# A change to a kernel

A Trainium2 kernel in raw Bass. Each change is traced through the code before it is run; then its result is given, and at the end why.

## The inputs

The reference program's inputs, by name, type and shape:

~~~text
x: float32 [1250, 512]
src: int32 [41250]
dst: int32 [41250]
node_vec1: float32 [1250, 1]
L0_gnn_f_w1: float32 [64, 16]
L0_gnn_f_b1: float32 [16]
L0_gnn_f_w2: float32 [16, 16]
L0_gnn_f_b2: float32 [16]
L0_gnn_s1_w: float32 [4, 16, 512]
L0_gnn_s1_b: float32 [4, 512]
L0_gnn_b1_w: float32 [4, 16, 512]
L0_gnn_b1_b: float32 [4, 512]
L0_gnn_wq: float32 [4, 512, 512]
L0_gnn_bq: float32 [4, 512]
L0_gnn_wk: float32 [4, 512, 512]
L0_gnn_bk: float32 [4, 512]
L0_gnn_wv: float32 [4, 512, 512]
L0_gnn_bv: float32 [4, 512]
L0_gnn_wo: float32 [4, 512, 512]
L0_gnn_bo: float32 [4, 512]
L0_gnn_s2_w: float32 [4, 16, 512]
L0_gnn_s2_b: float32 [4, 512]
L0_gnn_b2_w: float32 [4, 16, 512]
L0_gnn_b2_b: float32 [4, 512]
L0_gnn_m_w1: float32 [4, 512, 512]
L0_gnn_m_b1: float32 [4, 512]
L0_gnn_m_w2: float32 [4, 512, 512]
L0_gnn_m_b2: float32 [4, 512]
L0_mix_Wqkv: float32 [512, 1536]
L0_mix_bqkv: float32 [1536]
L0_mix_Pmat: float32 [64, 256]
L0_mix_Wproj: float32 [512, 512]
L0_mix_bproj: float32 [512]
L0_mix_W1: float32 [512, 1024]
L0_mix_b1: float32 [1024]
L0_mix_W2: float32 [1024, 512]
L0_mix_b2: float32 [512]
L0_mix_g1: float32 [512]
L0_mix_be1: float32 [512]
L0_mix_g2: float32 [512]
L0_mix_be2: float32 [512]
L0_ffn_gate_w: float32 [512, 16]
L0_ffn_gate_b: float32 [16]
L0_ffn_shared_w1: float32 [512, 768]
L0_ffn_shared_b1: float32 [768]
L0_ffn_shared_w2: float32 [384, 512]
L0_ffn_shared_b2: float32 [512]
L0_ffn_shared_act: float32 [5]
L0_ffn_expert_w1: float32 [16, 512, 768]
L0_ffn_expert_b1: float32 [16, 768]
L0_ffn_expert_w2: float32 [16, 384, 512]
L0_ffn_expert_b2: float32 [16, 512]
L0_ffn_expert_act: float32 [16, 5]
~~~

## The kernel

This version passes the check below. Parts that the changes do not touch are left out, as marked.

~~~python
from contextlib import ExitStack
import concourse.bass as bass
from concourse import mybir
F32 = mybir.dt.float32
F16 = mybir.dt.float16
I32 = mybir.dt.int32
U32 = mybir.dt.uint32
ALU = mybir.AluOpType
ACT = mybir.ActivationFunctionType
AX = mybir.AxisListType
ENG = mybir.EngineType
ds = bass.ds
N = 1250
D = 512
P = 125
NT = N // P
KC = D // 128
EPS = 1e-5
NOT_AN_EDGE = -1e30
BANK = 512
SPANS = [(0, 500), (500, 500), (1000, 250)]
GNN_LAYERS = 4
GNN_HEADS = 4
COND = 16
FREQ = 32
E_EDGES = 41250
EDGE_TILES = 8
EDGE_GROUPS = -(-E_EDGES // (128 * EDGE_TILES))
MIX_HEADS = 8
MIX_DH = 64
MIX_F = 256
MIX_H = 1024
# ... lines 33 to 38 stand in the diff
        self.count, self.seen = 0, {}
    def did(self, ins):
        ins.then_inc(self.sem, 1)
        self.count += 1
        return (self.sem, self.count)
    def need(self, *done):
        for d in done:
            if d is None:
                continue
            sem, value = d
            if self.seen.get(sem.name, 0) < value:
                self.eng.wait_ge(sem, value)
                self.seen[sem.name] = value
class Core:
    def __init__(self, nc, ctx):
        self.nc = nc
        mk = lambda name: ctx.enter_context(nc.semaphore(name))
        self.pe = Queue(nc.tensor, mk("pe_done"))
        self.dve = Queue(nc.vector, mk("dve_done"))
# ... lines 58 to 64 stand in the diff
        self.first = min(s.num for s in sems)
        self.last = max(s.num for s in sems)
# ... lines 67 to 88 stand in the diff
        self.dma_count = [0] * len(self.dma_sems)
        self.next_dma = 0
        self.bank_free = [None] * 8
        self.next_bank = 0
    def bank(self):
        b = self.next_bank
        self.next_bank = (b + 1) % 8
        self.pe.need(self.bank_free[b])
        return b
def build(nc, a, out):
    with ExitStack() as ctx:
        core = Core(nc, ctx)
        psum = ctx.enter_context(nc.psum_tensor("psum", [128, 8 * BANK], F32))
        ident = ctx.enter_context(nc.sbuf_tensor("ident", [128, 128], F32))
        xn_dram = nc.dram_tensor("xn_scratch", [N, D], F32)
        gnn_dram = nc.dram_tensor("gnn_scratch", [N, D], F32)
        sum_dram = nc.dram_tensor("sum_scratch", [N, D], F32)
        flag_dram = nc.dram_tensor("flag_scratch", [EDGE_GROUPS, NT], I32)
        core.psum, core.ident = psum, ident
        m = core.pool.did(nc.gpsimd.memset(ident[:], 0.0))
        core.pool.need(m)
        core.pool.did(nc.gpsimd.affine_select(out=ident[:], in_=ident[:], compare_op=ALU.not_equal, fill=1.0,
                                              base=0, pattern=[[-1, 128]], channel_multiplier=1))
        core.restart()
        with nc.sbuf_tensor("ln_count", [P, NT, N], F32) as ln_count:
            edge_counts(nc, core, a["src"], a["dst"], flag_dram, ln_count)
            gnn(nc, core, a, ln_count, xn_dram, gnn_dram)
        performer(nc, core, a, xn_dram, gnn_dram, sum_dram)
        moe(nc, core, a, sum_dram, out)
        core.restart()
def rows_view(dram):
    return dram[:, :].rearrange("(t p) d -> p t d", p=P)
def layer_norm_rows(nc, core, x, out, stat, mv, rstd, after=(), out_free=()):
    dve, act = core.dve, core.act
    for t in range(NT):
        dve.need(*after)
        s = dve.did(nc.vector.bn_stats(stat[:, t, :], x[:, t, :]))
    dve.need(s)
    for t in range(NT):
        s = dve.did(nc.vector.bn_aggr(mv[:, t, :], stat[:, t, :]))
    dve.need(s)
    s = dve.did(nc.vector.tensor_scalar(rstd[:, 0:NT], mv[:, :, 1], EPS, None, ALU.add))
    act.need(s)
    s = act.did(nc.scalar.activation(rstd[:, NT:2 * NT], rstd[:, 0:NT], ACT.Sqrt))
    dve.need(s)
    s = dve.did(nc.vector.reciprocal(rstd[:, 0:NT], rstd[:, NT:2 * NT]))
    dve.need(s, *out_free)
    return [dve.did(nc.vector.tensor_scalar(out[:, t, :], x[:, t, :], mv[:, t, 0:1], rstd[:, t:t + 1],
                                            ALU.subtract, ALU.mult)) for t in range(NT)]
def turn_tile(nc, core, src, n_chunks, done, width=128):
    pe = core.pe
    pe.need(done)
    b = core.bank()
    for c in range(n_chunks):
        ins = nc.tensor.transpose(core.psum[0:width, b * BANK + c * P:b * BANK + (c + 1) * P],
                                  src[:, c * width:(c + 1) * width], core.ident[0:P, 0:P])
    return b, pe.did(ins)
def turned(core, b, rows=128, n=KC):
    return core.psum[0:rows, b * BANK:b * BANK + n * P].rearrange("p (c n) -> p c n", n=P)
def rows_to_cols(nc, core, rows, cols, ready, free=()):
    out = []
    for t in range(NT):
        b, s = turn_tile(nc, core, rows[:, t, :], KC, ready[t])
        q = core.act if t % 2 else core.dve
        q.need(s, *free)
        dst = cols[:, :, t * P:(t + 1) * P]
        ins = nc.scalar.copy(dst, turned(core, b)) if t % 2 else nc.vector.tensor_copy(dst, turned(core, b))
        core.bank_free[b] = q.did(ins)
        out.append(core.bank_free[b])
    return out
def cols_product(nc, core, w, x, n_out, k_chunks, ready, evacuate):
    pe = core.pe
    for start, width in SPANS:
# ... lines 162 to 174 left out
        acc = core.psum[0:P, b * BANK:b * BANK + D]
        for k in range(k_chunks):
            ins = nc.tensor.matmul(acc, x(k, t * P, P), w(k), start=(k == 0), stop=(k == k_chunks - 1))
        core.bank_free[b] = evacuate(t, acc, pe.did(ins))
def edge_counts(nc, core, src, dst, flag_dram, ln_count):
    pe, dve, act, pool = core.pe, core.dve, core.act, core.pool
    T, G = EDGE_TILES, EDGE_GROUPS
# ... lines 182 to 184 left out
    psum = core.psum
    with ExitStack() as ctx:
        sb = lambda name, shape, dt=F32: ctx.enter_context(nc.sbuf_tensor(name, shape, dt))
        ends_i = sb("ends_i", [128, 2, G, T], I32)
        ends = sb("ends", [128, 2, G, T])
        low = sb("low", [128, G, T])
        iota = sb("iota", [128, N], F16)
        edge_of = sb("block_starts", [G, 2, NT])
        cur = sb("cur", [128, 2, T])
# ... lines 194 to 203 left out
        fill = dve.did(nc.vector.memset(ends_i[:], -1))
        z = dve.did(nc.vector.memset(zeros[:], 0.0))
        it = pool.did(nc.gpsimd.iota(iota[:], [[1, N]], base=0, channel_multiplier=0,
                                     allow_small_or_imprecise_dtypes=True))
# ... lines 208 to 211 left out
        got = []
# ... lines 213 to 249 left out
        with nc.Fori(0, NT) as j:
# ... lines 251 to 255 left out
            with nc.Fori(0, G) as g:
# ... lines 257 to 259 left out
                with nc.If(flag == 1):
# ... lines 261 to 268 left out
                    nc.vector.wait_ge(pe.sem, 1)
                    nc.vector.sem_clear(range(core.first, core.first + 2))
# ... lines 271 to 297 left out
def gnn(nc, core, a, ln_count, xn_dram, gnn_dram):
    pe, dve, act, pool = core.pe, core.dve, core.act, core.pool
    psum = core.psum
    H = GNN_HEADS
    Q_SCALE = float(128) ** -0.5
    with ExitStack() as ctx:
        sb = lambda name, shape, dt=F32: ctx.enter_context(nc.sbuf_tensor(name, shape, dt))
# ... lines 305 to 315 left out
        stat = sb("g_stat", [P, NT, 6])
        mv = sb("g_mv", [P, NT, 2])
        rstd = sb("g_rstd", [P, 2 * NT])
# ... lines 319 to 327 left out
        hidden = q_cols[0:COND, 3, :]
        gate = k_cols[0:COND, 0, :]
# ... lines 330 to 335 left out
        ones = dve.did(nc.vector.memset(cond[:], 1.0))
# ... lines 337 to 340 left out
        got_x = core.load(x[:], a["x"].rearrange("(t p) d -> p t d", p=P))
# ... lines 342 to 359 left out
        for n, (start, width) in enumerate(SPANS):
# ... lines 361 to 368 left out
        dve.need((act.sem, act.count))
# ... lines 370 to 372 left out
        for n, (start, width) in enumerate(SPANS):
# ... lines 374 to 380 left out
        done = layer_norm_rows(nc, core, x, x, stat, mv, rstd, after=(got_x,))
# ... lines 382 to 387 left out
        def conditioned_norm(which, got, x_free_rows):
# ... lines 389 to 413 left out
            return (act.sem, act.count)
# ... lines 415 to 418 left out
        with nc.Fori(0, GNN_LAYERS) as layer:
# ... lines 420 to 449 left out
            q_done, pe_q = (act.sem, act.count), (pe.sem, pe.count)
# ... lines 451 to 453 left out
            k_done, pe_k = (dve.sem, dve.count), (pe.sem, pe.count)
# ... lines 455 to 457 left out
            v_done, pe_v = (dve.sem, dve.count), (pe.sem, pe.count)
# ... lines 459 to 556 left out
            o_done = (act.sem, act.count)
# ... lines 558 to 564 left out
            dve.need((dve.sem, dve.count))
            y_ready = conditioned_norm(1, got_c, None)
            pool.need(got_b2, y_ready, (dve.sem, dve.count))
# ... lines 568 to 578 left out
            h_done = (act.sem, act.count)
# ... lines 580 to 584 left out
def performer(nc, core, a, xn_dram, gnn_dram, sum_dram):
    pe, dve, act, pool = core.pe, core.dve, core.act, core.pool
    psum = core.psum
    H, DH, F = MIX_HEADS, MIX_DH, MIX_F
    K_SUM_SMALL = 1e-6 * 16.0
    with ExitStack() as ctx:
        sb = lambda name, shape, dt=F32: ctx.enter_context(nc.sbuf_tensor(name, shape, dt))
        x = sb("p_x", [P, NT, D])
        h_rows = sb("p_h_rows", [P, NT, D])
        cols = sb("p_cols", [128, KC, N])
# ... lines 595 to 605 left out
        b1 = sb("p_b1", [128, MIX_H // 128])
        stat = sb("p_stat", [P, NT, 6])
        mv = sb("p_mv", [P, NT, 2])
        rstd = sb("p_rstd", [P, 2 * NT])
        mx = sb("p_mx", [P, 8])
        rden = sb("p_rden", [P, 4])
        got_x = core.load(x[:], rows_view(xn_dram))
# ... lines 613 to 618 left out
        got_b1 = core.load(b1[:, :], cvec(a["L0_mix_b1"]))
# ... lines 620 to 636 left out
        ready = norm_to_cols(0, (got_x,))
# ... lines 638 to 650 left out
        one = dve.did(nc.vector.memset(v_rows[:, :, :, DH:DH + 1], 1.0))
# ... lines 652 to 655 left out
        qkv_done = [(act.sem, act.count), (dve.sem, dve.count)]
        w1_view = a["L0_mix_W1"].rearrange("(c p) o -> p c o", p=128)
        w2_view = a["L0_mix_W2"].rearrange("(c p) o -> p c o", p=128)
        pe_qkv = (pe.sem, pe.count)
        got_w1 = [core.load(w[0][:], w1_view[:, :, 0:D], pe_qkv), core.load(w[1][:], w1_view[:, :, D:2 * D], pe_qkv)]
# ... lines 661 to 679 left out
        core.next_bank = 0
# ... lines 681 to 707 left out
        core.bank_free[6], core.bank_free[7] = free_acc[6], free_acc[7]
# ... lines 709 to 712 left out
        for n in range(len(work) + 2 * LAG):
# ... lines 714 to 724 left out
            if n >= LAG + 1 and n - LAG - 1 < len(work):
# ... lines 726 to 729 left out
                for half in range(2):
                    ins = nc.tensor.matmul(psum[0:P, b * BANK:b * BANK + DH + 1], qf_cols[:, m % 2, half, :],
# ... lines 732 to 743 left out
        for t in range(NT):
            x_b = pool.did(nc.gpsimd.tensor_tensor(x[:, t, :], x[:, t, :], bias_rows[:, 1, :], ALU.add))
        rows_to_cols(nc, core, h_rows, cols, tile_done)
        c_done = [(act.sem, act.count), (dve.sem, dve.count)]
        def add_to_x(t, acc, s):
            dve.need(s, x_b)
            return dve.did(nc.vector.tensor_tensor(x[:, t, :], x[:, t, :], acc, ALU.add))
        rows_product(nc, core, cs, lambda k: w[3][:, k, :], KC, (*c_done, got_wp), add_to_x)
        proj_done = (pe.sem, pe.count)
        got_w2 = [core.load(w[2][:], w2_view[:, 0:KC, :], proj_done), core.load(w[3][:], w2_view[:, KC:2 * KC, :], proj_done)]
        ready = norm_to_cols(1, ((dve.sem, dve.count),))
        pool.need(ready, (dve.sem, dve.count))
        for t in range(NT):
            x_b = pool.did(nc.gpsimd.tensor_tensor(x[:, t, :], x[:, t, :], bias_rows[:, 2, :], ALU.add))
        def to_hidden(o, start, width, acc, s):
            act.need(s)
            dst = q_cols if o < KC else k_cols
            return act.did(nc.scalar.activation(dst[:, o % KC, start:start + width], acc, ACT.Gelu,
                                                bias=b1[:, o:o + 1]))
        cols_product(nc, core, lambda k, o: w[o // KC][:, k, (o % KC) * 128:(o % KC + 1) * 128], cs, 2 * KC, KC,
                     (ready, *got_w1), to_hidden)
        h_done = (act.sem, act.count)
        cols_read = (pe.sem, pe.count)
        h2 = v_rows[:, :, :, :].rearrange("p t h d -> p (t h d)")[:, 0:NT * D].rearrange("p (t d) -> p t d", d=D)
        got_g = core.load(h_rows[:], rows_view(gnn_dram), cols_read)
        got_i = core.load(h2, a["x"].rearrange("(t p) d -> p t d", p=P), cols_read)
        pool.need(got_g, got_i)
        for t in range(NT):
            other = pool.did(nc.gpsimd.tensor_tensor(h_rows[:, t, :], h_rows[:, t, :], h2[:, t, :], ALU.add))
        pool.need(other, x_b)
        for t in range(NT):
            x_b = pool.did(nc.gpsimd.tensor_tensor(x[:, t, :], x[:, t, :], h_rows[:, t, :], ALU.add))
        rows_product(nc, core, lambda k, s0, n: (q_cols if k < KC else k_cols)[:, k % KC, s0:s0 + n],
                     lambda k: w[2 + k // KC][:, k % KC, :], 2 * KC, (h_done, *got_w2), add_to_x)
        core.load(rows_view(sum_dram), x[:], (dve.sem, dve.count))
        core.restart()
# ... lines 780 to 905 stand in the diff
                for c in range(IC):
                    g_, u_, sg = (scratch[n % 2][:, i, 0:width] for i in range(3))
                    banks = []
                    for half in range(2):
# ... lines 910 to 919 stand in the diff
                    for half, dst in enumerate((g_, u_)):
                        b, s = banks[half]
                        act.need(s)
# ... lines 923 to 960 stand in the diff
        'L0_gnn_wv', 'L0_gnn_bv', 'L0_gnn_wo', 'L0_gnn_bo', 'L0_gnn_s2_w', 'L0_gnn_s2_b', 'L0_gnn_b2_w',
        'L0_gnn_b2_b', 'L0_gnn_m_w1', 'L0_gnn_m_b1', 'L0_gnn_m_w2', 'L0_gnn_m_b2', 'L0_mix_Wqkv', 'L0_mix_bqkv',
        'L0_mix_Pmat', 'L0_mix_Wproj', 'L0_mix_bproj', 'L0_mix_W1', 'L0_mix_b1', 'L0_mix_W2', 'L0_mix_b2',
        'L0_mix_g1', 'L0_mix_be1', 'L0_mix_g2', 'L0_mix_be2', 'L0_ffn_gate_w', 'L0_ffn_gate_b',
        'L0_ffn_shared_w1', 'L0_ffn_shared_b1', 'L0_ffn_shared_w2', 'L0_ffn_shared_b2', 'L0_ffn_shared_act',
        'L0_ffn_expert_w1', 'L0_ffn_expert_b1', 'L0_ffn_expert_w2', 'L0_ffn_expert_b2', 'L0_ffn_expert_act']
def kernel(**inputs):
    import numpy as _np
    import concourse.bacc as _bacc
    from concourse import mybir as _mybir
    from concourse.bass_utils import run_bass_kernel_spmd as _run
    nc = _bacc.Bacc("TRN2", target_bir_lowering=False, num_devices=1)
    arrays, aps = {}, {}
    for name in _INS:
        v = _np.ascontiguousarray(inputs[name])
        arrays[f"in_{name}"] = v
        aps[name] = nc.dram_tensor(f"in_{name}", v.shape, _mybir.dt.from_np(v.dtype), kind="ExternalInput").ap()
    out = nc.dram_tensor("out_0", (N, D), F32, kind="ExternalOutput").ap()
# ... lines 979 to 981 left out
~~~

## The check

Each version is built for the chip and then run in the instruction-level simulator with its race detector on. The run must end, and the outputs must be finite and agree with the reference within bounds. A version can fail by a data race, a semaphore race, a deadlock, NaN or inf, wrong values, a read of memory that it has not written, or a refusal by the build. The simulator fills memory that was never written with NaN and refuses most reads of bytes that still belong to an earlier tile. The race detector takes semaphore waits and drains, with what follows from them, as order. Queue order serves between TensorE's matmuls and transposes, except in the row-tile case below; on another engine it does not order a compute instruction's write after an earlier compute instruction's read, whatever the distance. It also counts as data races, when nothing orders them, two engines on one PSUM bank and 32-partition quadrant, reads included; two matmuls from different row tiles of one tiling mode into one bank and quadrant; and two Pool instructions in which different Q7 cores both read or both write the same 16 partitions, the cores being counted from each operand's start partition. A wait on an engine's compute instruction covers its earlier compute instructions. Most reads of SBUF or PSUM bytes last written under another tensor's name are refused, padding included.

## Change 1, to the kernel above

~~~diff
--- before.py
+++ after.py
@@ -33,6 +33,12 @@
 EXPERTS = 16
 FFN_I = 384
 IC = FFN_I // 128
+SLOT_TILES = (2 * N + EXPERTS * 127) // 128
+SLOT_UNROLL = 4
+SLOT_ROUNDS = -(-SLOT_TILES // SLOT_UNROLL)
+SLOT_TILES_PADDED = SLOT_UNROLL * SLOT_ROUNDS + 2
+HW_DMAS, SW_DMAS = 24, 8
+ROUND = 1.5 * 2.0 ** 23
 class Queue:
     def __init__(self, eng, sem):
         self.eng, self.sem = eng, sem
@@ -58,7 +64,7 @@
         self.act = Queue(nc.scalar, mk("act_done"))
         self.pool = Queue(nc.gpsimd, mk("pool_done"))
         self.sp = Queue(nc.sync, mk("sp_unused"))
-        self.dma_sems = [mk(f"dma_done{i}") for i in range(24)]
+        self.dma_sems = [mk(f"dma_done{i}") for i in range(HW_DMAS)]
         self.cleared = mk("group_cleared")
         self.queues = [self.pe, self.dve, self.act, self.pool, self.sp]
         sems = [q.sem for q in self.queues] + self.dma_sems + [self.cleared]
@@ -67,22 +73,40 @@
         assert self.last - self.first == len(sems) - 1
         self.dma_count = [0] * len(self.dma_sems)
         self.next_dma = 0
+        self.sw_sems = [mk(f"pool_dma_done{i}") for i in range(SW_DMAS)]
+        self.sw_count, self.next_sw_dma = [0] * SW_DMAS, 0
         self.bank_free = [None] * 8
         self.next_bank = 0
     def load(self, out, in_, *after, by=None):
         q = by or self.sp
         q.need(*after)
         n = self.next_dma
-        self.next_dma = (n + 1) % len(self.dma_sems)
+        self.next_dma = (n + 1) % HW_DMAS
         if self.dma_count[n]:
             q.need((self.dma_sems[n], 16 * self.dma_count[n]))
         q.eng.dma_start(out, in_, allow_slow_non_contiguous=True).then_inc(self.dma_sems[n], 16)
         self.dma_count[n] += 1
         return (self.dma_sems[n], 16 * self.dma_count[n])
+    def indirect(self, dram, sbuf, index, scatter):
+        n = self.next_sw_dma
+        self.next_sw_dma = (n + 1) % SW_DMAS
+        if self.sw_count[n]:
+            self.pool.need((self.sw_sems[n], 16 * self.sw_count[n]))
+        at = bass.IndirectOffsetOnAxis(ap=index, axis=0)
+        if scatter:
+            ins = self.nc.gpsimd.indirect_dma_start(out=dram, out_offset=at, in_=sbuf, in_offset=None)
+        else:
+            ins = self.nc.gpsimd.indirect_dma_start(out=sbuf, out_offset=None, in_=dram, in_offset=at)
+        ins.then_inc(self.sw_sems[n], 16)
+        self.sw_count[n] += 1
+        return (self.sw_sems[n], 16 * self.sw_count[n])
     def restart(self):
         for n, c in enumerate(self.dma_count):
             if c:
                 self.sp.need((self.dma_sems[n], 16 * c))
+        for n, c in enumerate(self.sw_count):
+            if c:
+                self.sp.need((self.sw_sems[n], 16 * c))
         self.nc.all_engine_barrier(sems_to_clear=range(self.first, self.last + 1))
         for q in self.queues:
             q.count, q.seen = 0, {}
@@ -780,126 +804,242 @@
 def moe(nc, core, a, sum_dram, out):
     pe, dve, act, pool = core.pe, core.dve, core.act, core.pool
     psum = core.psum
+    S = SLOT_TILES_PADDED
+    xf_dram = nc.dram_tensor("normed_rows", [N, D], F32)
+    slot_dram = nc.dram_tensor("slot_nodes", [S * 128, 1], I32)
+    expert_dram = nc.dram_tensor("slot_experts", [S, 1], I32)
+    param_dram = nc.dram_tensor("swiglu_params", [EXPERTS + 1, 8], F32)
+    y_dram = nc.dram_tensor("slot_outputs", [SLOT_UNROLL * SLOT_ROUNDS * 128, D], F32)
     with ExitStack() as ctx:
         sb = lambda name, shape, dt=F32: ctx.enter_context(nc.sbuf_tensor(name, shape, dt))
         x = sb("m_x", [P, NT, D])
-        n_rows = sb("m_n_rows", [P, NT, D])
-        cols = sb("m_cols", [128, KC, N])
-        w1 = sb("m_w1", [128, KC, 2 * FFN_I])
-        w2 = sb("m_w2", [128, IC, D])
-        hidden = sb("m_hidden", [128, IC, N])
-        scratch = [sb(f"m_scratch{i}", [128, 3, 500]) for i in range(2)]
-        gate_w = sb("m_gate_w", [128, KC, EXPERTS])
-        gate_b = sb("m_gate_b", [P, EXPERTS])
-        cw = sb("m_cw", [P, NT, EXPERTS + 1])
-        cw_cur = sb("m_cw_cur", [P, NT])
-        cw_cols = sb("m_cw_cols", [EXPERTS, N])
-        b2 = sb("m_b2", [EXPERTS, D])
-        shared_b2 = sb("m_shared_b2", [P, D])
-        b1 = sb("m_b1", [128, 2, IC])
-        actp = sb("m_act", [128, 5])
-        clamp = sb("m_clamp", [128, 4])
-        stat = sb("m_stat", [P, NT, 6])
-        mv = sb("m_mv", [P, NT, 2])
-        rstd = sb("m_rstd", [P, 2 * NT])
-        logit = sb("m_logit", [P, NT, EXPERTS])
-        top = sb("m_top", [P, NT, 8])
-        top_i = sb("m_top_i", [P, NT, 8], U32)
-        top_f = sb("m_top_f", [P, NT, 2])
-        small = sb("m_small", [P, NT, 4])
-        lane = sb("m_lane", [P, EXPERTS])
-        pick = sb("m_pick", [P, 2, EXPERTS])
-        got_x = core.load(x[:], rows_view(sum_dram))
-        got = [core.load(gate_w[:], a["L0_ffn_gate_w"].rearrange("(c p) e -> p c e", p=128)),
-               core.load(gate_b[:], a["L0_ffn_gate_b"].partition_broadcast(P)),
-               core.load(b2[:], a["L0_ffn_expert_b2"]),
-               core.load(shared_b2[:], a["L0_ffn_shared_b2"].partition_broadcast(P))]
-        ln = pool.did(nc.gpsimd.iota(lane[:], [[1, EXPERTS]], base=0, channel_multiplier=0,
-                                     allow_small_or_imprecise_dtypes=True))
-        done = layer_norm_rows(nc, core, x, n_rows, stat, mv, rstd, after=(got_x,))
-        rows_to_cols(nc, core, n_rows, cols, done)
-        ready = [(act.sem, act.count), (dve.sem, dve.count)]
-        pe.need(*ready, *got)
-        dve.need(*got, ln)
-        for t in range(NT):
+        weight = sb("m_weight", [P, NT, 2])
+        pos = sb("m_pos", [P, 2 * NT], U32)
+        slot_node = sb("m_slot_node", [128, S], U32)
+        slot_rows_x = sb("m_slot_rows_x", [128, S, D])
+        slot_expert = sb("m_slot_expert", [1, S], I32)
+        with ExitStack() as first:
+            sb1 = lambda name, shape, dt=F32: first.enter_context(nc.sbuf_tensor(name, shape, dt))
+            n_rows = sb1("m_n_rows", [P, NT, D])
+            cols = sb1("m_cols", [128, KC, N])
+            w1 = sb1("m_w1", [128, KC, 2 * FFN_I])
+            w2 = sb1("m_w2", [128, IC, D])
+            hidden = sb1("m_hidden", [128, IC, N])
+            scratch = [sb1(f"m_scratch{i}", [128, 3, 500]) for i in range(2)]
+            gate_w = sb1("m_gate_w", [128, KC, EXPERTS])
+            gate_b = sb1("m_gate_b", [P, EXPERTS])
+            cw = sb1("m_cw", [P, NT, EXPERTS])
+            cw_cols = sb1("m_cw_cols", [EXPERTS, N])
+            b2 = sb1("m_b2", [EXPERTS, D])
+            shared_b2 = sb1("m_shared_b2", [P, D])
+            b1 = sb1("m_b1", [128, 2, IC])
+            shared_prm = sb1("m_shared_prm", [128, 8])
+            stat = sb1("m_stat", [P, NT, 6])
+            mv = sb1("m_mv", [P, NT, 2])
+            rstd = sb1("m_rstd", [P, 2 * NT])
+            logit = sb1("m_logit", [P, NT, EXPERTS])
+            top = sb1("m_top", [P, NT, 8])
+            top_i = sb1("m_top_i", [P, NT, 8], U32)
+            top_f = sb1("m_top_f", [P, NT, 2])
+            small = sb1("m_small", [P, NT, 4])
+            lane = sb1("m_lane", [P, EXPERTS])
+            node_id = sb1("m_node_id", [P, NT], I32)
+            zero_slots = sb1("m_zero_slots", [S, 128], I32)
+            slot_rows_i = sb1("m_slot_rows_i", [S, 128], I32)
+            slot_rows = sb1("m_slot_rows", [S, 128])
+            pick = sb1("m_pick", [P, 2, NT, EXPERTS])
+            member = sb1("m_member", [P, NT, EXPERTS])
+            before = sb1("m_before", [P, P])
+            ones = sb1("m_ones", [P, P])
+            start_of = sb1("m_start_of", [P, NT + 1, EXPERTS])
+            place = sb1("m_place", [P, NT, EXPERTS])
+            total = sb1("m_total", [P, EXPERTS])
+            tiles_of = sb1("m_tiles_of", [P, 3, EXPERTS])
+            pos_f = sb1("m_pos_f", [P, 2, NT])
+            slot_id = sb1("m_slot_id", [S, 1])
+            passed = sb1("m_passed", [S, EXPERTS])
+            expert_f = sb1("m_expert_f", [S, 1])
+            expert_i = sb1("m_expert_i", [S, 1], I32)
+            prm = sb1("m_prm", [EXPERTS + 1, 8])
+            raw = sb1("m_raw", [EXPERTS + 1, 2])
+            got_x = core.load(x[:], rows_view(sum_dram))
+            got_a = [core.load(prm[0:EXPERTS, 0:5], a["L0_ffn_expert_act"]),
+                     core.load(prm[EXPERTS:EXPERTS + 1, 0:5], a["L0_ffn_shared_act"].rearrange("(a n) -> a n", a=1))]
+            got = [core.load(gate_w[:], a["L0_ffn_gate_w"].rearrange("(c p) e -> p c e", p=128)),
+                   core.load(gate_b[:], a["L0_ffn_gate_b"].partition_broadcast(P)),
+                   core.load(b2[:], a["L0_ffn_expert_b2"]),
+                   core.load(shared_b2[:], a["L0_ffn_shared_b2"].partition_broadcast(P))]
+            got_w1 = core.load(w1[:], a["L0_ffn_shared_w1"].rearrange("(c p) o -> p c o", p=128))
+            got_w2 = core.load(w2[:], a["L0_ffn_shared_w2"].rearrange("(c p) o -> p c o", p=128))
+            got_b1 = [core.load(b1[:, n, :], a["L0_ffn_shared_b1"].rearrange("(c p n) -> p n c", p=128, n=2)[:, n, :])
+                      for n in range(2)]
+            pool.did(nc.gpsimd.iota(lane[:], [[1, EXPERTS]], base=0, channel_multiplier=0,
+                                    allow_small_or_imprecise_dtypes=True))
+            pool.did(nc.gpsimd.iota(slot_id[:], [[0, 1]], base=0, channel_multiplier=1,
+                                    allow_small_or_imprecise_dtypes=True))
+            s = pool.did(nc.gpsimd.iota(node_id[:], [[P, NT]], base=0, channel_multiplier=1))
+            pool.did(nc.gpsimd.memset(ones[:], 1.0))
+            pool.did(nc.gpsimd.memset(zero_slots[:], 0))
+            s = pool.did(nc.gpsimd.memset(before[:], 1.0))
+            pool.need(s)
+            consts = pool.did(nc.gpsimd.affine_select(out=before[:], in_=before[:], compare_op=ALU.is_gt, fill=0.0,
+                                                      base=0, pattern=[[1, P]], channel_multiplier=-1))
+            zeroed = core.load(slot_dram[:, :].rearrange("(s p) a -> s (p a)", p=128), zero_slots[:], consts)
+            dve.need(*got_a)
+            s = dve.did(nc.vector.scalar_tensor_tensor(raw[:], prm[:, 3:5], -1.0, prm[:, 3:5], ALU.mult, ALU.max))
+            act.need(s)
+            s = act.did(nc.scalar.activation(raw[:], raw[:], ACT.Exp, scale=-1.0))
+            act.need(s)
+            s = act.did(nc.scalar.activation(raw[:], raw[:], ACT.Ln, bias=1.0))
+            dve.need(s)
+            s = dve.did(nc.vector.scalar_tensor_tensor(prm[:, 3:5], prm[:, 3:5], 0.0, raw[:], ALU.max, ALU.add))
+            dve.need(s)
+            dve.did(nc.vector.tensor_scalar(prm[:, 5:7], prm[:, 3:5], -1.0, None, ALU.mult))
+            s = dve.did(nc.vector.memset(prm[:, 7:8], 0.0))
+            s = core.load(param_dram[:, :], prm[:], s)
+            got_prm = core.load(shared_prm[:], param_dram[EXPERTS, :].partition_broadcast(128), s)
+            done = layer_norm_rows(nc, core, x, n_rows, stat, mv, rstd, after=(got_x,))
+            xf_stored = core.load(rows_view(xf_dram), n_rows[:], done[-1])
+            rows_to_cols(nc, core, n_rows, cols, done)
+            ready = [(act.sem, act.count), (dve.sem, dve.count)]
+            pe.need(*ready, *got)
+            dve.need(*got, consts)
+            for t in range(NT):
+                b = core.bank()
+                for k in range(KC):
+                    ins = nc.tensor.matmul(psum[0:P, b * BANK:b * BANK + EXPERTS], cols[:, k, t * P:(t + 1) * P],
+                                           gate_w[:, k, :], start=(k == 0), stop=(k == KC - 1))
+                s = pe.did(ins)
+                dve.need(s)
+                core.bank_free[b] = s = dve.did(nc.vector.tensor_tensor(
+                    logit[:, t, :], psum[0:P, b * BANK:b * BANK + EXPERTS], gate_b[:, :], ALU.add))
+            dve.need(s)
+            s = dve.did(nc.vector.tensor_reduce(small[:, :, 0], logit[:], AX.X, ALU.max))
+            dve.need(s)
+            s = dve.did(nc.vector.tensor_scalar(small[:, :, 0], small[:, :, 0], -1.0, None, ALU.mult))
+            act.need(s)
+            for t in range(NT):
+                s = act.did(nc.scalar.activation(logit[:, t, :], logit[:, t, :], ACT.Exp, bias=small[:, t, 0:1],
+                                                 accum_out=small[:, t, 1:2]))
+            dve.need(s)
+            s = dve.did(nc.vector.reciprocal(small[:, :, 2], small[:, :, 1]))
+            dve.need(s)
+            for t in range(NT):
+                s = dve.did(nc.vector.tensor_scalar(logit[:, t, :], logit[:, t, :], small[:, t, 2:3], None, ALU.mult))
+            dve.need(s)
+            for t in range(NT):
+                s = dve.did(nc.vector.max(top[:, t, :], logit[:, t, :]))
+            dve.need(s)
+            for t in range(NT):
+                s = dve.did(nc.vector.max_index(top_i[:, t, :], top[:, t, :], logit[:, t, :]))
+            dve.need(s)
+            s = dve.did(nc.vector.tensor_copy(top_f[:], top_i[:, :, 0:2]))
+            s = dve.did(nc.vector.tensor_tensor(small[:, :, 0], top[:, :, 0], top[:, :, 1], ALU.add))
+            dve.need(s)
+            s = dve.did(nc.vector.reciprocal(small[:, :, 1], small[:, :, 0]))
+            dve.need(s)
+            for n in range(2):
+                s = dve.did(nc.vector.tensor_tensor(weight[:, :, n], top[:, :, n], small[:, :, 1], ALU.mult))
+            dve.need(s)
+            for t in range(NT):
+                for n in range(2):
+                    s = dve.did(nc.vector.tensor_scalar(pick[:, n, t, :], lane[:, :], top_f[:, t, n:n + 1], None,
+                                                        ALU.is_equal))
+            dve.need(s)
+            s = dve.did(nc.vector.tensor_tensor(member[:], pick[:, 0], pick[:, 1], ALU.add))
+            flat = lambda v: v.rearrange("p t e -> p (t e)")
+            pe.need(s, consts)
+            b_rank, b_tot = core.bank(), core.bank()
+            bank = lambda b, n=NT * EXPERTS, p=P: psum[0:p, b * BANK:b * BANK + n]
+            nc.tensor.matmul(bank(b_rank), before[:, :], flat(member[:]), start=True, stop=True)
+            s = pe.did(nc.tensor.matmul(bank(b_tot), ones[:, :], flat(member[:]), start=True, stop=True))
+            dve.need(s)
+            s = dve.did(nc.vector.tensor_reduce(total[:], bank(b_tot).rearrange("p (t e) -> p e t", e=EXPERTS), AX.X,
+                                                ALU.add))
+            dve.need(s)
+            s = dve.did(nc.vector.tensor_scalar(tiles_of[:, 0, :], total[:], 1.0 / 128, 127.0 / 256, ALU.mult, ALU.add))
+            dve.need(s)
+            s = dve.did(nc.vector.tensor_scalar(tiles_of[:, 0, :], tiles_of[:, 0, :], ROUND, None, ALU.add))
+            dve.need(s)
+            s = dve.did(nc.vector.tensor_scalar(tiles_of[:, 0, :], tiles_of[:, 0, :], -ROUND, None, ALU.add))
+            dve.need(s)
+            s = dve.did(nc.vector.tensor_copy(tiles_of[:, 1, :], tiles_of[:, 0, :]))
+            dve.need(s)
+            cur, step = 1, 1
+            while step < EXPERTS:
+                other = 3 - cur
+                dve.did(nc.vector.tensor_copy(tiles_of[:, other, 0:step], tiles_of[:, cur, 0:step]))
+                s = dve.did(nc.vector.tensor_tensor(tiles_of[:, other, step:], tiles_of[:, cur, step:],
+                                                    tiles_of[:, cur, 0:EXPERTS - step], ALU.add))
+                dve.need(s)
+                cur, step = other, 2 * step
+            ends = tiles_of[:, cur, :]
+            s = dve.did(nc.vector.tensor_tensor(start_of[:, 0, :], ends, tiles_of[:, 0, :], ALU.subtract))
+            s2 = dve.did(nc.vector.tensor_scalar(passed[:], tiles_of[0:S, cur, :], slot_id[:, 0:1], None, ALU.is_le))
+            dve.need(s, s2)
+            s = dve.did(nc.vector.tensor_scalar(start_of[:, 0, :], start_of[:, 0, :], 128.0, None, ALU.mult))
+            s2 = dve.did(nc.vector.tensor_reduce(expert_f[:], passed[:], AX.X, ALU.add))
+            dve.need(s, s2)
+            s2 = dve.did(nc.vector.tensor_scalar(expert_i[:], expert_f[:], float(EXPERTS - 1), None, ALU.min))
+            s2 = core.load(expert_dram[:, :], expert_i[:], s2)
+            got_e = core.load(slot_expert[:], expert_dram[:, :].rearrange("s a -> (s a)").rearrange(
+                "(a s) -> a s", a=1), s2)
+            for t in range(NT):
+                s = dve.did(nc.vector.tensor_tensor(start_of[:, t + 1, :], start_of[:, t, :],
+                                                    psum[0:P, b_tot * BANK + t * EXPERTS:b_tot * BANK + (t + 1) * EXPERTS],
+                                                    ALU.add))
+                dve.need(s)
+            s = dve.did(nc.vector.tensor_tensor(flat(place[:]), bank(b_rank), flat(start_of[:, 0:NT, :]), ALU.add))
+            core.bank_free[b_rank] = core.bank_free[b_tot] = s
+            dve.need(s)
+            for n in range(2):
+                s = dve.did(nc.vector.tensor_tensor(member[:], place[:], pick[:, n], ALU.mult))
+                dve.need(s)
+                s = dve.did(nc.vector.tensor_reduce(pos_f[:, n, :], member[:], AX.X, ALU.add))
+                dve.need(s)
+            s = dve.did(nc.vector.tensor_copy(pos[:, :], pos_f[:].rearrange("p n t -> p (n t)")))
+            pool.need(s, zeroed)
+            scattered = []
+            for n in range(2):
+                for t in range(NT):
+                    i = n * NT + t
+                    scattered.append(core.indirect(slot_dram[:, :], node_id[:, t:t + 1], pos[:, i:i + 1], scatter=True))
+            got_s = core.load(slot_rows_i[:], slot_dram[:, :].rearrange("(s p) a -> s (p a)", p=128), *scattered)
+            dve.need(got_s)
+            s = dve.did(nc.vector.tensor_copy(slot_rows[:], slot_rows_i[:]))
+            pe.need(s)
             b = core.bank()
-            for k in range(KC):
-                ins = nc.tensor.matmul(psum[0:P, b * BANK:b * BANK + EXPERTS], cols[:, k, t * P:(t + 1) * P],
-                                       gate_w[:, k, :], start=(k == 0), stop=(k == KC - 1))
-            s = pe.did(ins)
-            dve.need(s)
-            core.bank_free[b] = s = dve.did(nc.vector.tensor_tensor(
-                logit[:, t, :], psum[0:P, b * BANK:b * BANK + EXPERTS], gate_b[:, :], ALU.add))
-        dve.need(s)
-        s = dve.did(nc.vector.tensor_reduce(small[:, :, 0], logit[:], AX.X, ALU.max))
-        dve.need(s)
-        s = dve.did(nc.vector.tensor_scalar(small[:, :, 0], small[:, :, 0], -1.0, None, ALU.mult))
-        act.need(s)
-        for t in range(NT):
-            s = act.did(nc.scalar.activation(logit[:, t, :], logit[:, t, :], ACT.Exp, bias=small[:, t, 0:1],
-                                             accum_out=small[:, t, 1:2]))
-        dve.need(s)
-        s = dve.did(nc.vector.reciprocal(small[:, :, 2], small[:, :, 1]))
-        dve.need(s)
-        for t in range(NT):
-            s = dve.did(nc.vector.tensor_scalar(logit[:, t, :], logit[:, t, :], small[:, t, 2:3], None, ALU.mult))
-        dve.need(s)
-        for t in range(NT):
-            s = dve.did(nc.vector.max(top[:, t, :], logit[:, t, :]))
-        dve.need(s)
-        for t in range(NT):
-            s = dve.did(nc.vector.max_index(top_i[:, t, :], top[:, t, :], logit[:, t, :]))
-        dve.need(s)
-        dve.did(nc.vector.tensor_copy(top_f[:], top_i[:, :, 0:2]))
-        s = dve.did(nc.vector.tensor_tensor(small[:, :, 0], top[:, :, 0], top[:, :, 1], ALU.add))
-        dve.need(s)
-        s = dve.did(nc.vector.reciprocal(small[:, :, 1], small[:, :, 0]))
-        dve.need(s)
-        for n in range(2):
-            s = dve.did(nc.vector.tensor_tensor(small[:, :, 2 + n], top[:, :, n], small[:, :, 1], ALU.mult))
-        s = dve.did(nc.vector.memset(cw[:, :, EXPERTS], 1.0))
-        dve.need(s)
-        for t in range(NT):
-            for n in range(2):
-                s = dve.did(nc.vector.tensor_scalar(pick[:, n, :], lane[:, :], top_f[:, t, n:n + 1],
-                                                    small[:, t, 2 + n:3 + n], ALU.is_equal, ALU.mult))
-            dve.need(s)
-            s = dve.did(nc.vector.tensor_tensor(cw[:, t, 0:EXPERTS], pick[:, 0, :], pick[:, 1, :], ALU.add))
-            b, s2 = turn_tile(nc, core, cw[:, t, 0:EXPERTS], 1, s, width=EXPERTS)
-            dve.need(s2)
-            core.bank_free[b] = s = dve.did(nc.vector.tensor_copy(cw_cols[:, t * P:(t + 1) * P],
-                                                                  psum[0:EXPERTS, b * BANK:b * BANK + P]))
-        pool.need(*got, done[-1])
-        for t in range(NT):
-            x_b = pool.did(nc.gpsimd.tensor_tensor(x[:, t, :], x[:, t, :], shared_b2[:, :], ALU.add))
-        pe.need(s)
-        for t in range(NT):
-            b = core.bank()
-            s = pe.did(nc.tensor.matmul(psum[0:P, b * BANK:b * BANK + D], cw_cols[:, t * P:(t + 1) * P], b2[:, :],
-                                        start=True, stop=True))
-            dve.need(s, x_b)
-            core.bank_free[b] = dve.did(nc.vector.tensor_tensor(x[:, t, :], x[:, t, :],
-                                                                psum[0:P, b * BANK:b * BANK + D], ALU.add))
-        core.restart()
-        def expert(w1_src, w2_src, b1_src, act_src, weight_of):
-            got_w1 = core.load(w1[:], w1_src)
-            got_s = [core.load(b1[:, n, :], b1_src(n)) for n in range(2)] + [core.load(actp[:], act_src)]
-            got_w2 = core.load(w2[:], w2_src)
-            s = dve.did(nc.vector.tensor_copy(cw_cur[:], weight_of))
-            act.need(*got_s)
-            dve.need(*got_s)
-            s = dve.did(nc.vector.scalar_tensor_tensor(clamp[:, 0:2], actp[:, 3:5], -1.0, actp[:, 3:5],
-                                                       ALU.mult, ALU.max))
-            act.need(s)
-            s = act.did(nc.scalar.activation(clamp[:, 0:2], clamp[:, 0:2], ACT.Exp, scale=-1.0))
-            act.need(s)
-            s = act.did(nc.scalar.activation(clamp[:, 0:2], clamp[:, 0:2], ACT.Ln, bias=1.0))
-            dve.need(s)
-            s = dve.did(nc.vector.scalar_tensor_tensor(clamp[:, 0:2], actp[:, 3:5], 0.0, clamp[:, 0:2],
-                                                       ALU.max, ALU.add))
-            dve.need(s)
-            s = dve.did(nc.vector.tensor_scalar(clamp[:, 2:4], clamp[:, 0:2], -1.0, None, ALU.mult))
-            dve.need(s)
+            s = pe.did(nc.tensor.transpose(psum[0:128, b * BANK:b * BANK + S], slot_rows[:, :], core.ident[0:S, 0:S]))
+            dve.need(s)
+            core.bank_free[b] = dve.did(nc.vector.tensor_copy(slot_node[:], psum[0:128, b * BANK:b * BANK + S]))
+            pool.need(core.bank_free[b], xf_stored)
+            for i in range(S):
+                core.indirect(xf_dram[:, :], slot_rows_x[:, i, :], slot_node[:, i:i + 1], scatter=False)
+            for t in range(NT):
+                for n in range(2):
+                    s = dve.did(nc.vector.tensor_scalar(pick[:, n, t, :], pick[:, n, t, :], weight[:, t, n:n + 1],
+                                                        None, ALU.mult))
+            dve.need(s)
+            s = dve.did(nc.vector.tensor_tensor(cw[:], pick[:, 0], pick[:, 1], ALU.add))
+            for t in range(NT):
+                b, s2 = turn_tile(nc, core, cw[:, t, :], 1, s, width=EXPERTS)
+                dve.need(s2)
+                core.bank_free[b] = last = dve.did(nc.vector.tensor_copy(cw_cols[:, t * P:(t + 1) * P],
+                                                                         psum[0:EXPERTS, b * BANK:b * BANK + P]))
+            pool.need(*got, done[-1])
+            for t in range(NT):
+                x_b = pool.did(nc.gpsimd.tensor_tensor(x[:, t, :], x[:, t, :], shared_b2[:, :], ALU.add))
+            pe.need(last)
+            for t in range(NT):
+                b = core.bank()
+                s = pe.did(nc.tensor.matmul(psum[0:P, b * BANK:b * BANK + D], cw_cols[:, t * P:(t + 1) * P],
+                                            b2[:, :], start=True, stop=True))
+                dve.need(s, x_b)
+                core.bank_free[b] = dve.did(nc.vector.tensor_tensor(x[:, t, :], x[:, t, :],
+                                                                    psum[0:P, b * BANK:b * BANK + D], ALU.add))
+            act.need(got_prm, *got_b1)
+            dve.need(got_prm)
+            q = shared_prm
             free = [None, None]
             n = 0
             for start, width in SPANS:
@@ -910,10 +1050,9 @@
                         b = core.bank()
                         pe.need(got_w1)
                         for k in range(KC):
-                            first = c * 256 + half
+                            col = c * 256 + half
                             ins = nc.tensor.matmul(psum[0:128, b * BANK:b * BANK + width],
-                                                   w1[:, k, first:first + 255:2],
-                                                   cols[:, k, start:start + width],
+                                                   w1[:, k, col:col + 255:2], cols[:, k, start:start + width],
                                                    start=(k == 0), stop=(k == KC - 1))
                         banks.append((b, pe.did(ins)))
                     act.need(free[n % 2])
@@ -923,38 +1062,153 @@
                         core.bank_free[b] = act.did(nc.scalar.activation(
                             dst, psum[0:128, b * BANK:b * BANK + width], ACT.Identity, bias=b1[:, half, c:c + 1]))
                         dve.need(core.bank_free[b])
-                        s = dve.did(nc.vector.tensor_scalar(dst, dst, clamp[:, half:half + 1],
-                                                            clamp[:, 2 + half:3 + half], ALU.min, ALU.max))
+                        s = dve.did(nc.vector.tensor_scalar(dst, dst, q[:, 3 + half:4 + half],
+                                                            q[:, 5 + half:6 + half], ALU.min, ALU.max))
                         if half == 0:
                             act.need(s)
-                            sig = act.did(nc.scalar.activation(sg, g_, ACT.Sigmoid, scale=actp[:, 0:1]))
+                            sig = act.did(nc.scalar.activation(sg, g_, ACT.Sigmoid, scale=q[:, 0:1]))
                     dve.need(sig)
-                    s = dve.did(nc.vector.scalar_tensor_tensor(sg, g_, actp[:, 1:2], sg, ALU.mult, ALU.mult))
+                    s = dve.did(nc.vector.scalar_tensor_tensor(sg, g_, q[:, 1:2], sg, ALU.mult, ALU.mult))
                     dve.need(s)
                     free[n % 2] = dve.did(nc.vector.scalar_tensor_tensor(
-                        hidden[:, c, start:start + width], u_, actp[:, 2:3], sg, ALU.add, ALU.mult))
+                        hidden[:, c, start:start + width], u_, q[:, 2:3], sg, ALU.add, ALU.mult))
                     n += 1
             h_done = (dve.sem, dve.count)
-            def add_weighed(t, acc, s):
-                dve.need(s)
-                return dve.did(nc.vector.scalar_tensor_tensor(x[:, t, :], acc, cw_cur[:, t:t + 1], x[:, t, :],
-                                                              ALU.mult, ALU.add))
+            def add_shared(t, acc, s):
+                dve.need(s)
+                return dve.did(nc.vector.tensor_tensor(x[:, t, :], x[:, t, :], acc, ALU.add))
             rows_product(nc, core, lambda k, s0, m: hidden[:, k, s0:s0 + m], lambda k: w2[:, k, :], IC,
-                         (h_done, got_w2), add_weighed)
-        pvec = lambda v: v.partition_broadcast(128)
-        with nc.Fori(0, EXPERTS) as e:
-            one = lambda v: v[ds(e, 1)]
-            expert(a["L0_ffn_expert_w1"][ds(e, 1), :, :].rearrange("l (c p) o -> p (l c) o", p=128),
-                   a["L0_ffn_expert_w2"][ds(e, 1), :, :].rearrange("l (c p) o -> p (l c) o", p=128),
-                   lambda n: a["L0_ffn_expert_b1"][ds(e, 1), :].rearrange("l (c p n) -> p n (l c)", p=128, n=2)[:, n, :],
-                   a["L0_ffn_expert_act"][ds(e, 1), :].rearrange("l o -> (l o)").partition_broadcast(128),
-                   cw[:, :, ds(e, 1)].rearrange("p t e -> p (t e)"))
+                         (h_done, got_w2), add_shared)
             core.restart()
-        expert(a["L0_ffn_shared_w1"].rearrange("(c p) o -> p c o", p=128),
-               a["L0_ffn_shared_w2"].rearrange("(c p) o -> p c o", p=128),
-               lambda n: a["L0_ffn_shared_b1"].rearrange("(c p n) -> p n c", p=128, n=2)[:, n, :],
-               a["L0_ffn_shared_act"].partition_broadcast(128), cw[:, :, EXPERTS])
-        core.load(out.rearrange("(t p) d -> p t d", p=P), x[:], (dve.sem, dve.count))
+        U = SLOT_UNROLL
+        loop = ctx.enter_context(ExitStack())
+        sb = lambda name, shape, dt=F32: loop.enter_context(nc.sbuf_tensor(name, shape, dt))
+        rows = [sb(f"m_rows{i}", [128, D]) for i in range(2)]
+        ew1 = [sb(f"m_ew1_{i}", [128, KC, 2 * FFN_I]) for i in range(U)]
+        ew2 = [sb(f"m_ew2_{i}", [128, IC, D]) for i in range(U)]
+        eb1 = [sb(f"m_eb1_{i}", [128, 2 * FFN_I]) for i in range(U)]
+        eprm = [sb(f"m_eprm{i}", [128, 8]) for i in range(U)]
+        x_cols = [sb(f"m_x_cols{i}", [128, KC, 128]) for i in range(2)]
+        h = [sb(f"m_h{i}", [128, 2 * FFN_I]) for i in range(2)]
+        gate = [sb(f"m_gate{i}", [128, FFN_I]) for i in range(2)]
+        t_cols = [sb(f"m_t_cols{i}", [128, IC, 128]) for i in range(2)]
+        y = [sb(f"m_y{i}", [128, D]) for i in range(2)]
+        def load_tile(slot, u, *free):
+            core.sp.need(*free)
+            e = nc.sync.value_load(slot_expert[0:1, ds(slot, 1)], min_val=0, max_val=EXPERTS - 1)
+            got = []
+            got.append(core.load(ew1[u][:], a["L0_ffn_expert_w1"][ds(e, 1), :, :].rearrange(
+                "l (c p) o -> p (l c) o", p=128)))
+            got.append(core.load(eb1[u][:], a["L0_ffn_expert_b1"][ds(e, 1), :].rearrange("l o -> (l o)")
+                                 .partition_broadcast(128)))
+            got.append(core.load(eprm[u][:], param_dram[ds(e, 1), :].rearrange("l o -> (l o)")
+                                 .partition_broadcast(128)))
+            got.append(core.load(ew2[u][:], a["L0_ffn_expert_w2"][ds(e, 1), :, :].rearrange(
+                "l (c p) o -> p (l c) o", p=128)))
+            return got
+        def turn_into(src, n, dst, ready, free):
+            pe.need(ready)
+            b = core.bank()
+            for c in range(n):
+                ins = nc.tensor.transpose(psum[0:128, b * BANK + c * 128:b * BANK + (c + 1) * 128],
+                                          src[:, c * 128:(c + 1) * 128], core.ident[:, :])
+            s = pe.did(ins)
+            act.need(s, free)
+            core.bank_free[b] = act.did(nc.scalar.copy(dst, psum[0:128, b * BANK:b * BANK + n * 128].rearrange(
+                "p (c n) -> p c n", n=128)))
+            return core.bank_free[b]
+        UP_BANKS = (0, 2)
+        load_tile(0, 0)
+        load_tile(1, 1)
+        core.restart()
+        with nc.Fori(0, SLOT_ROUNDS) as it:
+            got = {}
+            h_free = [None, None]
+            up_free = [None, None]
+            rows_free = [None, None]
+            x_free, t_free, y_free = [None, None], [None, None], [None, None]
+            done1, done2 = {}, {}
+            core.next_bank = 4
+            def bank_small():
+                if core.next_bank < 4 or core.next_bank > 7:
+                    core.next_bank = 4
+                b = core.next_bank
+                core.next_bank = 4 + (b - 3) % 4
+                pe.need(core.bank_free[b])
+                return b
+            core.bank, kept = bank_small, core.bank
+            for u in range(2, U):
+                got[u] = load_tile(U * it + u, u)
+            def up(u):
+                v = u % 2
+                need = got.get(u, [])
+                pe.need(*need)
+                pool.need(rows_free[v])
+                s = pool.did(nc.gpsimd.tensor_copy(rows[v][:], slot_rows_x[:, ds(U * it + u, 1), :].rearrange(
+                    "p a d -> p (a d)")))
+                s = rows_free[v] = turn_into(rows[v], KC, x_cols[v][:], s, x_free[v])
+                pe.need(s, up_free[v])
+                base = UP_BANKS[v] * BANK
+                for c0, cn in ((0, 512), (512, 256)):
+                    for k in range(KC):
+                        ins = nc.tensor.matmul(psum[0:128, base + c0:base + c0 + cn], x_cols[v][:, k, :],
+                                               ew1[u][:, k, c0:c0 + cn], start=(k == 0), stop=(k == KC - 1))
+                s = x_free[v] = pe.did(ins)
+                done1[u] = s
+                q = eprm[u]
+                dve.need(s, *need, h_free[v])
+                act.need(*need)
+                up_free[v] = s = dve.did(nc.vector.tensor_tensor(h[v][:], psum[0:128, base:base + 2 * FFN_I],
+                                                                 eb1[u][:], ALU.add))
+                dve.need(s)
+                g_, u_ = h[v][:, 0:2 * FFN_I:2], h[v][:, 1:2 * FFN_I:2]
+                s = dve.did(nc.vector.tensor_scalar(g_, g_, q[:, 3:4], q[:, 5:6], ALU.min, ALU.max))
+                dve.did(nc.vector.tensor_scalar(u_, u_, q[:, 4:5], q[:, 6:7], ALU.min, ALU.max))
+                act.need(s)
+                s = act.did(nc.scalar.activation(gate[v][:], g_, ACT.Sigmoid, scale=q[:, 0:1]))
+                dve.need(s)
+                s = dve.did(nc.vector.scalar_tensor_tensor(gate[v][:], g_, q[:, 1:2], gate[v][:], ALU.mult, ALU.mult))
+                dve.need(s)
+                return dve.did(nc.vector.scalar_tensor_tensor(gate[v][:], u_, q[:, 2:3], gate[v][:],
+                                                              ALU.add, ALU.mult))
+            def down(u, ready):
+                v = u % 2
+                s = turn_into(gate[v], IC, t_cols[v][:], ready, t_free[v])
+                h_free[v] = s
+                b = core.bank()
+                pe.need(s)
+                for k in range(IC):
+                    ins = nc.tensor.matmul(psum[0:128, b * BANK:b * BANK + D], t_cols[v][:, k, :], ew2[u][:, k, :],
+                                           start=(k == 0), stop=(k == IC - 1))
+                s = t_free[v] = done2[u] = pe.did(ins)
+                act.need(s, y_free[v])
+                core.bank_free[b] = s = act.did(nc.scalar.copy(y[v][:], psum[0:128, b * BANK:b * BANK + D]))
+                y_free[v] = core.load(y_dram[ds((U * it + u) * 128, 128), :], y[v][:], s, by=core.act)
+            swiglu = {}
+            for u in range(U + 1):
+                if u < U:
+                    swiglu[u] = up(u)
+                if u >= 1:
+                    down(u - 1, swiglu[u - 1])
+                if 1 <= u <= 2:
+                    load_tile(U * it + U + u - 1, u - 1, done1[u - 1], done2[u - 1], swiglu[u - 1])
+            core.bank = kept
+            core.restart()
+        loop.close()
+        sb = lambda name, shape, dt=F32: ctx.enter_context(nc.sbuf_tensor(name, shape, dt))
+        back = [sb(f"m_back{i}", [P, D]) for i in range(4)]
+        free = [None] * 4
+        for i in range(2 * NT):
+            n, t = i % 2, i // 2
+            j = n * NT + t
+            pool.need(free[i % 4])
+            s = core.indirect(y_dram[:, :], back[i % 4][:], pos[:, j:j + 1], scatter=False)
+            dve.need(s)
+            free[i % 4] = s = dve.did(nc.vector.scalar_tensor_tensor(x[:, t, :], back[i % 4][:], weight[:, t, n:n + 1],
+                                                                     x[:, t, :], ALU.mult, ALU.add))
+            dve.need(s)
+            if n == 1:
+                core.load(out[t * P:(t + 1) * P, :], x[:, t, :], s)
         core.restart()
 _INS = ['x', 'src', 'dst', 'node_vec1', 'L0_gnn_f_w1', 'L0_gnn_f_b1', 'L0_gnn_f_w2', 'L0_gnn_f_b2', 'L0_gnn_s1_w',
         'L0_gnn_s1_b', 'L0_gnn_b1_w', 'L0_gnn_b1_b', 'L0_gnn_wq', 'L0_gnn_bq', 'L0_gnn_wk', 'L0_gnn_bk',
~~~

### Trace

**Step 1, the hunks in order.**
- Hunk 1: SLOT_TILES = (2500 + 2032)//128 = 35, SLOT_ROUNDS = 9, SLOT_TILES_PADDED = 38.
- Hunks 2 and 3: eight `pool_dma_done` semaphores, a method `indirect`, and further waits in `restart`.
- Hunk 4: `moe` gains five DRAM tensors, routing buffers in `first`, scatter, gather, and the shared expert.
- Hunks 5 and 6: the shared expert keeps its pipeline, with `col` and `shared_prm`.
- Last part of hunk 6: `Fori(0, 9)` over slot tiles on PSUM banks 0–3 and 4–7, then an indirect gather of `y_dram` and a store per tile.

**Step 2, semaphores.** `sw_sems` are made after `first` and `last` are fixed, so `range(self.first, self.last + 1)` leaves them uncleared. Are the counts still right afterwards? `restart` does not reset `sw_count`, so targets stay absolute: 20 scatters + 38 gathers + 20 final gathers = 78, at most 10 per semaphore, value 160. `indirect` waits for the previous DMA on its semaphore, so one is in flight per semaphore. No indirect DMA sits in a Fori. The repeated waits there are on values already reached.

**Step 3, space, in bytes per partition.** Held throughout: ident 512, x 20480, weight 80, pos 80, slot_node 152, slot_rows_x 38·2048 = 77824, slot_expert 152; sum 99280. The `first` set: n_rows 20480, cols 20000, w1 12288, w2 6144, hidden 15000, scratch 12000, the rest near 18400; total about 203600. The loop set: rows 4096, ew1 49152, ew2 24576, eb1 12288, eprm 128, x_cols 4096, h 6144, gate 3072, t_cols 3072, y 4096 = 110720. The total is 210000. The Trainium skill's SBUF page gives 224 − 16, about 208 KiB. About 2,800 bytes remain, and rounding about 30 tensors to 32 bytes costs less than that.

**Step 4, parameters.** `prm` rows 0–15 and 16 are loaded and `dve.need(*got_a)` waits. Each of the four softplus steps waits for the last. Columns 5:7 and 7 are written before the store, which waits on the memset and so on both. `got_prm` waits for the store. Every byte of the `[17, 8]` store is written.

**Step 5, routing.** Does the rounding give a ceiling? With total 128k + r, the value is k + r/128 + 0.496: r=0 rounds to k, r=1 gives .504 and k+1, r=127 gives 1.488 and k+1. The ROUND addition and subtraction are separate fp32 writes with waits. The scan takes steps 1, 2, 4, 8 with cur 1→2→1→2→1; each trip waits on its second instruction, which covers the copy. `start_of[:, 0]` = ends − counts, the exclusive sum. `before[k, m]` stays 1 where m − k > 0, so the matmul counts earlier rows. `start_of[t+1]` adds tile t's totals. Positions are thus unique, below 35·128 = 4480, and exact in fp32.
`member` is overwritten after PE read it: DVE waited for the `b_tot` matmul, which covers the `b_rank` one. `passed` counts ends ≤ slot, and the minimum with 15 bounds the expert.

**Step 6, scatter.** `node_id` is 125t + p, matching `rows_view`. Its iota precedes the `before` memset, on which Pool waits. `pool.need(s, zeroed)` orders the zero fill and `pos` before the first scatter. Can two scatters race? Up to eight are in flight on `slot_dram`. Their element addresses are distinct by step 5, and each index occurs once. The Trainium skill's DMA page asks for unique indices within one DMA, which holds. Had the race detector taken the whole `slot_dram[:, :]` as written, it would object; nothing shown says how an indirect range is counted. This stays open as a risk. `got_s` waits on all twenty.

**Step 7, gather.** The transpose of `[38, 128]` with `ident[0:38, 0:38]` gives `[128, 38]`, copied to U32. Unused slots hold node 0, so all 38 gathers read written rows. `xf_stored` is waited for. The loop reads `slot_rows_x` only after `restart`, where SP waits on all sw semaphores before the barrier.

**Step 8, x in the first part.** Pool adds `shared_b2` after `done[-1]`; DVE adds the bias product after `x_b`. `add_shared` rereads x on DVE; by then DVE has waited on higher counts of its own semaphore in the expert pipeline. The name `first` now means the stack, and the column variable was renamed `col`.

**Step 9, slot loop, trip 0.** Tiles 0 and 1 are preloaded and the restart waits for them; `got` holds u=2,3. up(0): Pool copies rows[0], PE transposes in bank 4, ACT fills x_cols[0], PE writes columns 0–511 in bank 0 and 512–767 in bank 1, and DVE reads them after the PE wait. up(1) uses banks 2–3. The small banks go 4, 5, 6, 7, 4, because 4 + (b−3)%4 maps 7 to 4; each reuse waits on `bank_free`.
up(2) reuses v=0: `rows_free`, `x_free`, `up_free` and `h_free` were all set by up(0) and down(0), since down(0) is emitted at u=1. `gate[0]` is rewritten by ACT after ACT's own wait on the transposes in down(0). The final product reads `u_`, whose clamp precedes the `gate` product waited on.

**Step 10, prefetch.** At u=1, `load_tile(4it+4, 0, done1[0], done2[0], swiglu[0])` covers the readers of ew1, ew2, eb1 and eprm, the ACT sigmoid included through the swiglu chain. Trip 4 prefetches 20 and 21; trip 8 prefetches 36 and 37, within 38 entries. DMA use per trip is 8 + 8 + 4 = 20 of 24 semaphores. SP's waits concern only compute that needs no later SP load, so no cycle forms. y stores cover rows 0 to 4607, the size of `y_dram`; `y_free` gates the reuse of y.

**Step 11, ending.** `loop.close()` follows a barrier, and `back` reuses those bytes but DMA writes it first. At i=4, Pool waits for `free[0]`. x[:, t] takes n=0, then n=1 after a DVE wait, then the store waits on the second. Gathered rows are below 4480, all written. Gate and linear columns interleave (0::2, 1::2), as the original bias view does.

**Step 12, operands.** Pool touches only SBUF. PSUM writes come from PE alone. DVE ops take at most one PSUM input, including `bank(b_rank)` with `start_of`. The value load reads slot_expert after the barrier.

**Step 13, weighing.** No fault was met. The riskiest access is the set of overlapping scatters into `slot_dram`, closed by distinct `pos` values and by `*scattered` before the read back; next is the margin of about 2,800 bytes. The forecast is a pass, with a data race report on the scatters as the main alternative.

Verdict before the run: it passes the check (chance of passing: 77 in 100).

### Result

The version passed the check.

## Why change 1 passed

A near version failed with a semaphore race:

~~~text
SemaphoreRace: Pool (I-7280) drains, which waits for semaphore $129 dma_done24 to reach 64, the software DGE's count for the DMAs it queued on it, but the semaphore is at 16 after being decremented or cleared without a dma_reset: on hardware Pool is still waiting (dma_reset the semaphore before clearing it).
~~~

From that version to this one (the hunks that bear on the fault; 6 others are left out):

~~~diff
--- before.py
+++ after.py
@@ -64,5 +65,5 @@
         self.pool = Queue(nc.gpsimd, mk("pool_done"))
         self.sp = Queue(nc.sync, mk("sp_unused"))
-        self.dma_sems = [mk(f"dma_done{i}") for i in range(HW_DMAS + SW_DMAS)]
+        self.dma_sems = [mk(f"dma_done{i}") for i in range(HW_DMAS)]
         self.cleared = mk("group_cleared")
         self.queues = [self.pe, self.dve, self.act, self.pool, self.sp]
@@ -72,5 +73,7 @@
         assert self.last - self.first == len(sems) - 1
         self.dma_count = [0] * len(self.dma_sems)
-        self.next_dma = self.next_sw_dma = 0
+        self.next_dma = 0
+        self.sw_sems = [mk(f"pool_dma_done{i}") for i in range(SW_DMAS)]
+        self.sw_count, self.next_sw_dma = [0] * SW_DMAS, 0
         self.bank_free = [None] * 8
         self.next_bank = 0
@@ -86,8 +89,8 @@
         return (self.dma_sems[n], 16 * self.dma_count[n])
     def indirect(self, dram, sbuf, index, scatter):
-        n = HW_DMAS + self.next_sw_dma
-        self.next_sw_dma = (self.next_sw_dma + 1) % SW_DMAS
-        if self.dma_count[n]:
-            self.pool.need((self.dma_sems[n], 16 * self.dma_count[n]))
+        n = self.next_sw_dma
+        self.next_sw_dma = (n + 1) % SW_DMAS
+        if self.sw_count[n]:
+            self.pool.need((self.sw_sems[n], 16 * self.sw_count[n]))
         at = bass.IndirectOffsetOnAxis(ap=index, axis=0)
         if scatter:
@@ -95,16 +98,19 @@
         else:
             ins = self.nc.gpsimd.indirect_dma_start(out=sbuf, out_offset=None, in_=dram, in_offset=at)
-        ins.then_inc(self.dma_sems[n], 16)
-        self.dma_count[n] += 1
-        return (self.dma_sems[n], 16 * self.dma_count[n])
+        ins.then_inc(self.sw_sems[n], 16)
+        self.sw_count[n] += 1
+        return (self.sw_sems[n], 16 * self.sw_count[n])
     def restart(self):
         for n, c in enumerate(self.dma_count):
             if c:
                 self.sp.need((self.dma_sems[n], 16 * c))
+        for n, c in enumerate(self.sw_count):
+            if c:
+                self.sp.need((self.sw_sems[n], 16 * c))
         self.nc.all_engine_barrier(sems_to_clear=range(self.first, self.last + 1))
         for q in self.queues:
             q.count, q.seen = 0, {}
         self.dma_count = [0] * len(self.dma_sems)
-        self.next_dma = self.next_sw_dma = 0
+        self.next_dma = 0
         self.bank_free = [None] * 8
         self.next_bank = 0
@@ -999,4 +1006,14 @@
                     scattered.append(core.indirect(slot_dram[:, :], node_id[:, t:t + 1], pos[:, i:i + 1], scatter=True))
             got_s = core.load(slot_rows_i[:], slot_dram[:, :].rearrange("(s p) a -> s (p a)", p=128), *scattered)
+            dve.need(got_s)
+            s = dve.did(nc.vector.tensor_copy(slot_rows[:], slot_rows_i[:]))
+            pe.need(s)
+            b = core.bank()
+            s = pe.did(nc.tensor.transpose(psum[0:128, b * BANK:b * BANK + S], slot_rows[:, :], core.ident[0:S, 0:S]))
+            dve.need(s)
+            core.bank_free[b] = dve.did(nc.vector.tensor_copy(slot_node[:], psum[0:128, b * BANK:b * BANK + S]))
+            pool.need(core.bank_free[b], xf_stored)
+            for i in range(S):
+                core.indirect(xf_dram[:, :], slot_rows_x[:, i, :], slot_node[:, i:i + 1], scatter=False)
             for t in range(NT):
                 for n in range(2):
@@ -1086,8 +1097,5 @@
             core.sp.need(*free)
             e = nc.sync.value_load(slot_expert[0:1, ds(slot, 1)], min_val=0, max_val=EXPERTS - 1)
-            dve.need(*free)
-            s = dve.did(nc.vector.tensor_copy(node[u][:], slot_node[:, ds(slot, 1)]))
-            pool.need(s, *free)
-            got = [core.indirect(xf_dram[:, :], rows[u][:], node[u][:, 0:1], scatter=False)]
+            got = []
             got.append(core.load(ew1[u][:], a["L0_ffn_expert_w1"][ds(e, 1), :, :].rearrange(
                 "l (c p) o -> p (l c) o", p=128)))
@@ -1111,11 +1119,12 @@
             return core.bank_free[b]
         UP_BANKS = (0, 2)
-        first_loads = load_tile(0, 0) + load_tile(1, 1)
-        core.sp.need(*first_loads)
+        load_tile(0, 0)
+        load_tile(1, 1)
         core.restart()
-        with nc.Fori(0, SLOT_TILES_PADDED // U - 1) as it:
+        with nc.Fori(0, SLOT_ROUNDS) as it:
             got = {}
             h_free = [None, None]
             up_free = [None, None]
+            rows_free = [None, None]
             x_free, t_free, y_free = [None, None], [None, None], [None, None]
             done1, done2 = {}, {}
~~~

The easiest place to break is the semaphores of the Pool-issued indirect DMAs across `restart`. The rule comes from the message: the software DGE keeps its own count of the DMAs queued on a semaphore, and that semaphore must not be cleared without a dma_reset where Pool later drains with a DMA queued on it.

In the near version, `range(HW_DMAS + SW_DMAS)` put `dma_done24` inside the range given to `sems_to_clear`. Its 20 scatters put three DMAs on it (the first, ninth and seventeenth), or 48. `restart` cleared it. The indirect gather of `load_tile(0, 0)` then added 16. That matches a queued count of 64 and a semaphore at 16 when Pool drains, likely in the `restart` after `first_loads`.

Here `self.sw_sems` is made after `self.first` and `self.last` are computed, so the barrier never clears it, and `sw_count` is never reset. Absolute targets allow no indirect DMA in a `Fori`, whose body is traced once. The gathers therefore moved ahead of the loop into `slot_rows_x`, and the loop only copies from it. The totals are 20 + 38 + 20 = 78 DMAs, at most ten per semaphore, so 160.

On a chip. No chip run of this version is shown, and a pass in the simulator leaves that open.

The trace in hindsight. The forecast was right. Step 2 decided it: uncleared semaphores, absolute counts, and no indirect DMA in the loop. It closed this as arithmetic and did not name the queue count that makes such a clear illegal. Step 13 then ranked the scatters and the space margin as the risks instead.

Recounted: 99280 + 110720 = 210000 bytes, about 2,800 left. Step 3's "about 30 tensors" is 35, whose rounding costs at most 1085 bytes, so its closure stands.

The result settles two doubts for this checker and build: the overlapping scatters in step 6 raise no race, and the space suffices. Step 6 had left open how indirect ranges are counted.

To carry over. When Pool-issued indirect DMAs are added to a kernel that clears semaphores at barriers, check that their semaphores lie outside the cleared range and their counts are not reset, or that a dma_reset of them goes before the clear. Then check that no such DMA sits in a runtime loop where an absolute target would go stale.
